# A change to a kernel

A Trainium2 kernel in raw Bass. Each change is traced through the code before it is run; then its result is given, and at the end why.

## The inputs

From the reference program:

~~~python
kernel_name = 'mk_conv_seq_d2_conv_nchw512_r4_c5bf84'
~~~

The reference program's inputs, by name, type and shape:

~~~text
x: float32 [8, 128, 32, 32]
L0_conv_ln1_g: float32 [128]
L0_conv_ln1_b: float32 [128]
L0_conv_in_w: float32 [384, 128]
L0_conv_in_b: float32 [384]
L0_conv_out_w: float32 [128, 128]
L0_conv_out_b: float32 [128]
L0_conv_ln2_g: float32 [128]
L0_conv_ln2_b: float32 [128]
L0_conv_fc1_w: float32 [256, 128]
L0_conv_fc1_b: float32 [256]
L0_conv_fc2_w: float32 [128, 256]
L0_conv_fc2_b: float32 [128]
L1_conv_wq: float32 [64, 128]
L1_conv_bq: float32 [64]
L1_conv_wk: float32 [64, 128]
L1_conv_bk: float32 [64]
L1_conv_wv: float32 [64, 128]
L1_conv_bv: float32 [64]
L1_conv_wo: float32 [128, 64]
L1_conv_bo: float32 [128]
~~~

## The kernel

This version passes the check below. Parts that the changes do not touch are left out, as marked.

~~~python
from contextlib import ExitStack
import concourse.bass as bass
from concourse import mybir
F32 = mybir.dt.float32
F32R = mybir.dt.float32r
BF16 = mybir.dt.bfloat16
ACT = mybir.ActivationFunctionType
ALU = mybir.AluOpType
AXIS_X = mybir.AxisListType.X
IMAGES, C, SIDE = 8, 128, 32
WIN = 8
KEYS = WIN * WIN
TOKENS = SIDE * SIDE
HALF = TOKENS // 2
WH = HALF // KEYS
PAIRS = WH // 2
# ... lines 17 to 19 left out
E = 64
EPS = 1e-5
SCORE_SCALE = DH ** -0.5
VB = DH + 1
Q_, K_, O_, F1_, F2_ = 0, 1, 2, 3, 5
class Loop:
    def __init__(self, eng, i):
        self.eng, self.i, self.kept = eng, i, {}
    def number(self, a, b):
        if isinstance(self.i, int):
            return a * self.i + b
        if (a, b) not in self.kept:
            self.kept[a, b] = self.eng.snap(self.i * a + b)
# ... lines 33 to 43 stand in the diff
        return self.loop.number(2 * times, times * (self.c - back + 1))
    def of_parity(self, back=0, times=1):
# ... lines 46 to 51 stand in the diff
    with ctx:
        def sb(name, shape, dt=F32):
            return ctx.enter_context(nc.sbuf_tensor(name, shape, dt))
        def sem(name):
# ... lines 56 to 62 left out
        kv_rows = sb("kv_rows", [2 * E, C])
        wo_rows = sb("wo_rows", [C, E])
        wq_rows = sb("wq_rows", [E, C])
        cols = sb("cols", [128, 16])
        G1, B1, G2, B2, INB, OUTB, FC1B, FC2B, BO, BQ = 0, 1, 2, 3, 4, 7, 8, 10, 11, 12
        kv_bias = sb("kv_bias", [128, 2 * E])
        wT = sb("wT", [128, 10, C])
# ... lines 70 to 74 left out
        fc1_b2 = sb("fc1_b2", [128, 2])
        out_b2 = sb("out_b2", [128, 1])
        head_a = sb("head_a", [128, 2])
        ident = sb("ident", [128, 128])
        neg_ident = sb("neg_ident", [128, 128], BF16)
        minus_half = sb("minus_half", [128, 4])
        table_sink = sb("table_sink", [128, 3])
        x_in = sb("x_in", [C, 2, HALF])
        x_res = sb("x_res", [C, 2, HALF])
# ... lines 84 to 104 left out
        o_tok = sb("o_tok", [128, PAIRS, C])
        o_h = sb("o_h", [C, HALF], F32R)
        o_l = sb("o_l", [C, HALF], F32R)
        y1 = sb("y1", [C, 2, HALF])
        stats2 = sb("stats2", [128, 4, 6])
        mv2 = sb("mv2", [128, 4, 2])
        rstd2 = sb("rstd2", [128, 4])
        yn_tok = sb("yn_tok", [128, 4, C])
        yn_h = sb("yn_h", [C, HALF], F32R)
        yn_l = sb("yn_l", [C, HALF], F32R)
        hid = sb("hid", [128, 2, HALF])
        hid_h = sb("hid_h", [128, 2, HALF], F32R)
        hid_l = sb("hid_l", [128, 2, HALF], F32R)
        y2 = sb("y2", [C, HALF])
        y2_h = sb("y2_h", [C, 2, HALF], F32R)
        y2_l = sb("y2_l", [C, 2, HALF], F32R)
        kv_tok = sb("kv_tok", [128, 2, 4, 2 * E])
# ... lines 122 to 133 left out
        p_a = [bank("p_a0"), bank("p_a1")]
        p_c = [bank("p_c0"), bank("p_c1")]
# ... lines 136 to 142 left out
        x_res_set = sem("x_res_set")
# ... lines 144 to 146 left out
        q_ready, q_high, q_low, k_ready, k_high, k_low = (
            sem("q_ready"), sem("q_high"), sem("q_low"), sem("k_ready"), sem("k_high"), sem("k_low"))
        v_ready, v_kept = sem("v_ready"), sem("v_kept")
# ... lines 150 to 153 left out
        attn_ready, inv_ready, o_tok_ready = sems("attn_ready", 4), sems("inv_ready", 4), sems("o_tok_ready", 4)
        oT_ready, o_high, o_low, proj_ready, y1_ready = (
            sem("oT_ready"), sem("o_high"), sem("o_low"), sem("proj_ready"), sem("y1_ready"))
        yT_ready, ln2_stats, ln2_mv, ln2_var, ln2_rstd, yn_tok_set = (
            sem("yT_ready"), sem("ln2_stats"), sem("ln2_mv"), sem("ln2_var"), sem("ln2_rstd"), sem("yn_tok_set"))
        ynT_ready, yn_high, yn_low = sem("ynT_ready"), sem("yn_high"), sem("yn_low")
        fc1_ready, hid_high, hid_full, hid_low = sems("fc1_ready", 2), sems("hid_high", 2), sems("hid_full", 2), sems("hid_low", 2)
        fc2_ready, y2_ready, y2_high, y2_low = sem("fc2_ready"), sem("y2_ready"), sem("y2_high"), sem("y2_low")
        kv_ready, kv_kept = sem("kv_ready"), sem("kv_kept")
# ... lines 163 to 168 left out
        QKV_W_LOADS, W_LOADS = 4, 16
        def col(k, n=1, rows=128):
            return cols[0:rows, k:k + n]
        def in_windows(half, v):
# ... lines 173 to 178 stand in the diff
            step_even(first, more=True, c=False)
            step_odd(first, more=True, d=False)
            with eng.Fori(1, IMAGES - 1) as i:
                body = Loop(eng, i)
                step_even(body, more=True, c=True)
                step_odd(body, more=True, d=True)
            step_even(last, more=False, c=True)
            step_odd(last, more=False, d=True)
# ... lines 187 to 189 left out
        def _(sp):
# ... lines 191 to 194 left out
            x_rows = x.rearrange("b c (h row) win -> b h c (row win)", h=2)
            def load_x(h):
                src = x_rows[h.loop.number(1, h.c // 2), h.par]
                if h.follows(2):
                    sp.wait_ge(xT_ready, h.n(2))
                if h.follows(2):
                    sp.wait_ge(x_res_set, h.n(2))
                sp.dma_start(x_in[:, h.par, :], src).then_inc(x_dma[h.par], 16)
# ... lines 203 to 224 left out
            def spread_q(h):
                sp.wait_ge(q_high, h.n())
                if h.follows(2):
                    sp.wait_ge(scoreT_ready[PAIRS - 1], h.n(2))
                for j in range(QUADS):
                    head_pair = slice(32 * j, 32 * j + 32)
                    sp.dma_start(qd_h[head_pair, h.par, j, :].bitcast(F32), q_h[head_pair, :].bitcast(F32)).then_inc(q_high_dma, 16)
                sp.wait_ge(q_low, h.n())
                for j in range(QUADS):
                    head_pair = slice(32 * j, 32 * j + 32)
                    sp.dma_start(qd_l[head_pair, h.par, j, :].bitcast(F32), q_l[head_pair, :].bitcast(F32)).then_inc(q_low_dma, 16)
            def spread_v(h):
                sp.wait_ge(v_kept, h.n())
                if h.follows(2):
                    sp.wait_ge(attn_ready[PAIRS - 1], h.n(2))
# ... lines 240 to 267 left out
            def epilogue(loop):
                store(loop, 0)
                for half in range(2):
                    sp.wait_ge(out_dma[half], 16 * IMAGES)
            images(sp, prologue, step_even, step_odd, epilogue)
        @block.gpsimd
        def _(pool):
            pool.memset(ident[:], 0.0).then_inc(ident_set, 1)
# ... lines 276 to 279 left out
            pool.tensor_scalar(neg_ident[:], ident[:], -1.0, None, ALU.mult).then_inc(const_ready, 1)
            pool.memset(minus_half[:], -0.5).then_inc(const_ready, 1)
# ... lines 282 to 289 left out
            def residual(h):
                pool.wait_ge(x_dma[h.par], h.of_parity(times=16))
                if h.follows(2):
                    pool.wait_ge(y1_ready, h.n(2))
                waited()
                for v in range(2):
                    last = pool.tensor_scalar(in_windows(x_res[:, h.par, :], v), in_rows(x_in[:, h.par, :], v),
                                              out_b2[:, 0:1], None, ALU.add)
                last.then_inc(x_res_set, 1)
            def rstd(h, mv, mv_set, var_set, out_, out_set, read):
                pool.wait_ge(mv_set, h.n())
# ... lines 301 to 309 stand in the diff
                pool.wait_ge(k_low, h.n())
                waited()
                pool.tensor_scalar(kd_l[:, h.par, :, 0, :], k_l[:].bitcast(F32).rearrange("p (win k) -> p win k", k=KEYS),
                                   head_a[:, 0:1], None, ALU.mult).then_inc(kd_low[0], 1)
            def hidden_low(h, t):
                pool.wait_ge(hid_high[t], h.n())
                pool.wait_ge(hid_full[t], h.n())
                if h.follows(1):
                    pool.wait_ge(fc2_ready, h.n(1))
# ... lines 319 to 325 stand in the diff
                rstd(h, mv2, ln2_mv, ln2_var, rstd2, ln2_rstd, yn_tok_set)
            def prologue(loop):
                rstd1_of(loop.half(0))
# ... lines 329 to 334 left out
            def step(loop, b, with_a, with_next, with_c, with_tail):
                a, next_a, c, tail = loop.half(b.c + 1), loop.half(b.c + 2), loop.half(b.c - 1), loop.half(b.c - 2)
                if with_tail:
                    y2_low_part(tail)
                if with_c:
                    rstd2_of(c)
                if with_a:
                    residual(a)
                    k_low_block(a)
                if with_next:
                    rstd1_of(next_a)
                if with_c:
                    hidden_low(c, 0)
                    hidden_low(c, 1)
            def step_even(loop, more, c):
                step(loop, loop.half(0), True, more, c, c)
# ... lines 351 to 360 stand in the diff
            def three_passes(dst, blocks, moving):
                passes = [(weight, moving_part) for (b_h, b_l), (m_h, m_l) in zip(blocks, moving)
                          for weight, moving_part in ((b_h, m_h), (b_h, m_l), (b_l, m_h))]
                for k, (weight, moving_part) in enumerate(passes):
                    last = pe.matmul(dst, weight, moving_part, start=k == 0, stop=k == len(passes) - 1)
                return last
            def weights(b):
                return wh[:, b, :], wl[:, b, :]
            def load_qkv_weights():
                pe.wait_ge(qkv_w_dma, 16 * QKV_W_LOADS)
                for k in range(3):
                    last = pe.transpose(p_score[:, C * k:C * k + C], in_w_rows[:, k, :], ident[:])
                last.then_inc(wT_ready, 1)
                pe.wait_ge(wT_kept, 1)
                for k in range(3):
                    last = pe.matmul(p_d[:, k:k + 1], wT[:, k, :], col(B1), start=True, stop=True)
                last.then_inc(bias_ready, 1)
            def load_weights():
# ... lines 379 to 381 left out
                for k, weight in enumerate(blocks):
                    pe.transpose(p_c[k // 4][:, C * (k % 4):C * (k % 4) + C], weight, ident[:])
                pe.transpose(p_c[1][0:E, 2 * C:3 * C], wo_rows[:], ident[:]).then_inc(wT_ready, 1)
            def load_biases():
# ... lines 386 to 389 left out
                pe.matmul(p_d[:, 8:9], wT[:, 3, :], qkv_b[:, 2:3], start=True, stop=True).then_inc(bias_ready, 1)
            def a_transpose(h):
                pe.wait_ge(x_dma[h.par], h.of_parity(times=16))
                if h.follows(1):
                    pe.wait_ge(v_kept, h.n(1))
# ... lines 395 to 397 left out
            def a_back(h):
# ... lines 399 to 401 left out
                if h.follows(1):
                    pe.wait_ge(k_low, h.n(1))
# ... lines 404 to 406 left out
            def a_q(h):
                pe.wait_ge(xn_high, h.n())
                pe.wait_ge(xn_low, h.n())
                three_passes(p_a[0][:], [weights(Q_)], [(xn_h[:], xn_l[:])]).then_inc(q_ready, 1)
            def a_k(h):
                pe.wait_ge(xn_full, h.n())
                three_passes(p_a[1][:], [weights(K_)], [(xn_h[:], xn_l[:])]).then_inc(k_ready, 1)
# ... lines 414 to 420 left out
            def b_score(h, p):
                if p == 0:
                    pe.wait_ge(q_high_dma, h.n(times=16 * QUADS))
                    pe.wait_ge(kd_high[0], h.n())
                    pe.wait_ge(kd_high[1], h.n())
                    if h.follows(1):
                        pe.wait_ge(max_ready[PAIRS - 1], h.n(1))
# ... lines 428 to 435 left out
            def b_scoreT(h, p):
                pe.wait_ge(max_wide_ready[p], h.n())
                if p == 0:
                    pe.wait_ge(q_low_dma, h.n(times=16 * QUADS))
                    pe.wait_ge(kd_low[0], h.n())
                    pe.wait_ge(kd_low[1], h.n())
                    if h.follows(1):
                        pe.wait_ge(probs_ready[PAIRS - 1], h.n(1))
# ... lines 444 to 449 left out
                for win in range(2):
                    window = 2 * p + win
                    for k, (kd, qd) in enumerate(((kd_h, qd_h), (kd_h, qd_l), (kd_l, qd_h))):
                        last = pe.matmul(dst[:, win], kd[:, h.par, window], qd[:, h.par, :, KEYS * window:KEYS * (window + 1)],
                                         start=False, stop=win == 1 and k == 2, skip_group_check=True)
                last.then_inc(scoreT_ready[p], 1)
            def b_attn(h, p):
                pe.wait_ge(probs_ready[p], h.n())
                if p == 0:
                    pe.wait_ge(v_dma, h.n(times=16 * 4))
                    if h.follows(1):
                        pe.wait_ge(o_tok_ready[PAIRS - 1], h.n(1))
                else:
                    pe.wait_ge(o_tok_ready[p - 1], h.n())
                for win in range(2):
                    for j in range(QUADS):
                        last = pe.matmul(p_attn[64 * win:64 * win + 64, 2 * VB * j:2 * VB * (j + 1)],
                                         probs[:, p % 2, win, j, :],
                                         vd[:, h.par, 2 * p + win, :, :, j].rearrange("row a d -> row (a d)"),
# ... lines 469 to 496 stand in the diff
                pe.wait_ge(yn_low, h.n())
# ... lines 498 to 519 stand in the diff
                    tile = kv_tok[:, n // 4, n % 4]
                    last = pe.matmul(p_d[0:E, 0:E], tile[:, E:2 * E], tile[:, 0:E], start=n == 0, stop=n == 7)
                last.then_inc(kvT_ready, 1)
            def d_bT(loop, c):
                pe.wait_ge(kvT_kept, loop.image(c))
                pe.sem_inc(pe_waits, 1)
                pe.matmul(p_d[0:E, 0:C], kvT[:], wT[0:E, 9, :], start=True, stop=True).then_inc(bT_ready, 1)
            def d_mT(loop, c):
                pe.wait_ge(bT_kept, loop.image(c))
                pe.matmul(p_d[:, 0:C], wq_rows[:], bT[:], start=True, stop=True)
                pe.matmul(p_d[:, C:C + 1], bT[:], col(BQ, rows=E), start=True, stop=True).then_inc(mT_ready, 1)
            def d_final(loop, c, half, dst):
                if half == 0:
# ... lines 533 to 539 stand in the diff
            def prologue(loop):
                a = loop.half(0)
                pe.wait_ge(ident_set, 2)
# ... lines 543 to 547 left out
                a_k(a)
                a_v(a)
                load_weights()
# ... lines 551 to 557 stand in the diff
                    c_transpose(c)
                if with_a:
                    a_back(a)
                b_score(b, 1)
                b_scoreT(b, 0)
                if with_c:
                    c_project(c)
                b_score(b, 2)
                if with_tail:
                    c_fc2(tail)
                b_attn(b, 0)
                if with_c:
                    c_yT(c)
                if with_a:
                    a_q(a)
                if with_tail:
                    c_kv(tail)
                b_scoreT(b, 1)
                b_score(b, 3)
                if with_d:
                    d_kvT(loop, -1)
                if with_a:
                    a_k(a)
                b_attn(b, 1)
                if with_a:
                    a_v(a)
                if with_d:
                    d_bT(loop, -1)
                b_scoreT(b, 2)
                if with_c:
                    c_back(c)
                if with_d:
# ... lines 590 to 599 stand in the diff
                if with_d:
                    d_final(loop, -1, 1, p_d)
                b_attn(b, 3)
# ... lines 603 to 621 stand in the diff
                d_final(loop, 0, 0, p_d)
                pe.wait_ge(v_kept, 2 * IMAGES)
                d_final(loop, 0, 1, p_a[0])
            images(pe, prologue, step_even, step_odd, epilogue)
        @block.scalar
        def _(act):
            def load_exp_table(h):
                if h.follows(1):
                    act.wait_ge(exp_table, h.n(1))
                act.activation(table_sink[:, 0:1], ident[:, 0:1], ACT.Exp).then_inc(exp_table, 1)
            def load_silu_table(h):
                if h.follows(1):
                    act.wait_ge(silu_table, h.n(1))
                act.activation(table_sink[:, 1:2], ident[:, 0:1], ACT.Silu).then_inc(silu_table, 1)
# ... lines 636 to 645 left out
            def a_q(h):
                act.wait_ge(q_ready, h.n())
                if h.follows(1):
                    act.wait_ge(q_high_dma, h.n(1, times=16 * QUADS))
                act.activation(q_h[:], p_a[0][:], ACT.Identity, bias=qkv_b[:, 0:1]).then_inc(q_high, 1)
            def a_k(h):
# ... lines 652 to 656 left out
                act.activation(k_h[:], p_a[1][:], ACT.Identity, bias=qkv_b[:, 1:2]).then_inc(k_high, 1)
            def a_k_block(h, a):
                if h.follows(2):
                    act.wait_ge(scoreT_ready[PAIRS - 1], h.n(2))
                act.wait_ge(k_high, h.n())
                act.activation(kd_h[:, h.par, :, a, :], k_h[:].bitcast(F32).rearrange("p (win k) -> p win k", k=KEYS),
                               ACT.Copy, scale=head_a[:, a:a + 1]).then_inc(kd_high[a], 1)
            def a_k_low_block(h):
                if h.follows(2):
                    act.wait_ge(scoreT_ready[PAIRS - 1], h.n(2))
                act.wait_ge(k_low, h.n())
                act.activation(kd_l[:, h.par, :, 1, :], k_l[:].bitcast(F32).rearrange("p (win k) -> p win k", k=KEYS),
                               ACT.Copy, scale=head_a[:, 1:2]).then_inc(kd_low[1], 1)
            def a_v(h):
                act.wait_ge(v_ready, h.n())
                if h.follows(1):
                    act.wait_ge(v_dma, h.n(1, times=16 * 4))
                act.activation(v_tok[:], p_a[0][:], ACT.Copy).then_inc(v_kept, 1)
            def b_exp(h, p):
# ... lines 676 to 681 left out
                act.activation(probs[:, p % 2], p_scoreT[:].rearrange("row (win j q) -> row win j q", win=2, j=QUADS),
                               ACT.Exp, scale=SCORE_SCALE).then_inc(probs_ready[p], 1)
            def b_widen(h, p):
                act.wait_ge(max_ready[p], h.n())
                act.wait_ge(scoreT_ready[p - 2], h.n())
                act.activation(max_wide[:, p % 2], row_max[:, p % 2].unsqueeze(2).to_broadcast([128, HEADS, KEYS]),
                               ACT.Copy).then_inc(max_wide_ready[p], 1)
            def c_y2(h):
# ... lines 690 to 714 stand in the diff
                    act.wait_ge(out_dma[half], loop.image(c - 1, times=16))
                for v in range(2):
                    last = act.activation(in_rows(out_sb[:, half, :], v), in_windows(p_d[:], v), ACT.Identity,
                                          bias=d_col[:, 0:1])
                last.then_inc(fin_kept[half], 1)
            def prologue(loop):
                a = loop.half(0)
                act.wait_ge(ident_set, 2)
                act.activation(table_sink[:, 2:3], ident[:, 0:1], ACT.Exp)
# ... lines 724 to 726 left out
                a_q(a)
                a_k(a)
                a_k_block(a, 0)
# ... lines 730 to 736 stand in the diff
                    a_xn(a)
                b_exp(b, 0)
                b_widen(b, 2)
                if with_tail:
                    c_y2(tail)
                if with_a:
                    a_q(a)
                b_exp(b, 1)
                if with_a:
                    a_k(a)
                    a_k_block(a, 0)
                    a_v(a)
                b_widen(b, 3)
# ... lines 750 to 755 stand in the diff
                    d_out(loop, -1, 0)
                if with_a:
                    a_k_low_block(a)
                b_exp(b, 3)
                load_silu_table(b)
# ... lines 761 to 780 stand in the diff
        def _(dve):
            dve.memset(qd_h[:, 0].bitcast(F32), 0.0).then_inc(q_zero_set[0], 1)
            dve.memset(qd_l[:, 0].bitcast(F32), 0.0).then_inc(q_zero_set[0], 1)
            dve.wait_ge(ident_set, 2)
            heads = ident[:].rearrange("p (j a d) -> p a j d", j=QUADS, a=2)
            for a in range(2):
                dve.tensor_reduce(head_a[:, a:a + 1], heads[:, a], mybir.AxisListType.XY, ALU.add).then_inc(const_ready, 1)
            def load_qkv_weights():
                dve.wait_ge(wT_ready, 1)
                dve.tensor_copy(wT[:, 0:3, :], p_score[:, 0:3 * C]).then_inc(wT_kept, 1)
                dve.wait_ge(wT_kept, 1)
                dve.tensor_scalar(w_full[:, Q_:K_ + 1, :], wT[:, 0:2, :], col(G1), None, ALU.mult)
                dve.tensor_scalar(wv_cols[:].rearrange("p (a d j) -> p a d j", a=2, d=DH),
                                  wT[:, 2, :].rearrange("p (j a d) -> p a d j", j=QUADS, a=2), col(G1), None, ALU.mult
# ... lines 795 to 798 left out
                dve.tensor_tensor(wl[:, 0:2], w_full[:, 0:2], wh[:, 0:2].bitcast(F32), ALU.subtract).then_inc(w_ready, 1)
                dve.wait_ge(bias_ready, 1)
                dve.tensor_tensor(qkv_b[:], p_d[:, 0:3], col(INB, 3), ALU.add).then_inc(bias_kept, 1)
            def load_weights():
                dve.wait_ge(wT_ready, 2)
                dve.tensor_copy(wT[:, 3:7, :], p_c[0][:])
                dve.tensor_copy(wT[0:E, 9, :], p_c[1][0:E, 2 * C:3 * C])
                dve.tensor_copy(wT[:, 7:9, :], p_c[1][:, 0:2 * C]).then_inc(wT_kept, 1)
            def load_biases():
                dve.wait_ge(bias_ready, 2)
                dve.tensor_tensor(fc1_b2[:], p_d[:, 3:5], col(FC1B, 2), ALU.add)
                dve.tensor_tensor(out_b2[:], p_d[:, 8:9], col(OUTB), ALU.add).then_inc(ob_kept, 1)
            def split_weights():
                dve.wait_ge(wT_kept, 2)
                dve.tensor_copy(w_full[:, O_, :], wT[:, 3, :])
                dve.tensor_scalar(w_full[:, F1_:F1_ + 2, :], wT[:, 4:6, :], col(G2), None, ALU.mult)
                dve.tensor_copy(w_full[:, F2_:F2_ + 2, :], wT[:, 6:8, :]).then_inc(w_scaled, 1)
                dve.wait_ge(w_scaled, 2)
                dve.tensor_copy(wh[:, 2:7], w_full[:, 2:7]).then_inc(w_high, 1)
                dve.wait_ge(w_high, 2)
# ... lines 819 to 839 stand in the diff
            def a_stats(h):
                statistics(h, p_a[0], xT_ready, stats1, ln1_stats, mv1, ln1_mv, xn_tok_set)
            def a_norm(h):
                normalise(h, xn_tok, p_a[0], mv1, rstd1, ln1_rstd, xn_tok_set, xnT_ready)
            def a_xn(h):
# ... lines 845 to 847 left out
                for v in range(2):
                    last = dve.tensor_tensor(in_windows(xn_l[:], v), in_rows(p_a[1][:], v),
                                             in_windows(xn_h[:].bitcast(F32), v), ALU.subtract)
                last.then_inc(xn_low, 1)
            def a_q(h):
                dve.wait_ge(q_high, h.n())
                if h.follows(1):
                    dve.wait_ge(q_low_dma, h.n(1, times=16 * QUADS))
                dve.scalar_tensor_tensor(q_l[:], p_a[0][:], qkv_b[:, 0:1], q_h[:].bitcast(F32),
                                         ALU.add, ALU.subtract).then_inc(q_low, 1)
            def a_k(h):
# ... lines 859 to 863 left out
                dve.scalar_tensor_tensor(k_l[:], p_a[1][:], qkv_b[:, 1:2], k_h[:].bitcast(F32),
                                         ALU.add, ALU.subtract).then_inc(k_low, 1)
            def b_max(h, p):
# ... lines 867 to 872 left out
                dve.tensor_reduce(row_max[:, p % 2], p_score[:].rearrange("row (h k) -> row h k", h=HEADS), AXIS_X, ALU.max
                                  ).then_inc(max_ready[p], 1)
            def b_widen_first(h, p):
# ... lines 876 to 878 left out
                dve.tensor_copy(max_wide[:, p], row_max[:, p].unsqueeze(2).to_broadcast([128, HEADS, KEYS])
                                ).then_inc(max_wide_ready[p], 1)
            def b_norm(h, p):
# ... lines 882 to 885 left out
                heads = p_attn[:, 0:HEADS * VB].rearrange("row (h d) -> row h d", h=HEADS)
                dve.reciprocal(inv_sum[:], heads[:, :, DH]).then_inc(inv_ready[p], 1)
                dve.wait_ge(inv_ready[p], h.n())
                dve.tensor_tensor(o_tok[:, p, :].rearrange("row (h d) -> row h d", h=HEADS), heads[:, :, 0:DH],
                                  inv_sum[:].unsqueeze(2).to_broadcast([128, HEADS, DH]), ALU.mult
                                  ).then_inc(o_tok_ready[p], 1)
            def c_o(h):
# ... lines 893 to 924 stand in the diff
            def d_bT(loop, c):
                dve.wait_ge(bT_ready, loop.image(c))
                dve.tensor_copy(bT[:], p_d[0:E, 0:C]).then_inc(bT_kept, 1)
            def d_mT(loop, c):
# ... lines 929 to 933 left out
                dve.tensor_tensor(mT[:], p_d[:, 0:C], ident[:], ALU.add).then_inc(mT_kept, 1)
                dve.tensor_tensor(d_col[:], p_d[:, C:C + 1], col(BO), ALU.add).then_inc(d_kept, 1)
                dve.wait_ge(mT_kept, loop.image(c))
                dve.tensor_copy(m_h[:], mT[:]).then_inc(m_high, 1)
                dve.wait_ge(m_high, loop.image(c))
                dve.tensor_tensor(m_l[:], mT[:], m_h[:].bitcast(F32), ALU.subtract).then_inc(m_low, 1)
            def hidden_low(h, t):
# ... lines 941 to 947 stand in the diff
                for v in range(2):
                    last = dve.tensor_scalar(in_rows(out_sb[:, 1, :], v), in_windows(p_a[0][:], v), d_col[:, 0:1],
                                             None, ALU.add)
                last.then_inc(fin_kept[1], 1)
            def prologue(loop):
# ... lines 953 to 957 left out
                a_q(a)
                a_k(a)
                a_stats(loop.half(1))
# ... lines 961 to 967 stand in the diff
                if with_c:
                    c_o(c)
                b_max(b, 1)
                b_widen_first(b, 1)
                if with_c:
                    c_y1(c)
                b_max(b, 2)
                if with_a:
                    a_xn(a)
                if with_tail:
                    c_y2(tail)
                b_norm(b, 0)
                if not with_c:
                    split_weights()
                if with_c:
                    c_stats(c)
                if with_a:
                    a_q(a)
                if with_tail:
                    c_kv(tail)
                b_max(b, 3)
                if with_d:
                    d_kvT(loop, -1)
                if with_c:
                    c_norm(c)
                if with_a:
                    a_k(a)
                if with_d:
                    d_bT(loop, -1)
                b_norm(b, 1)
                if with_d:
                    d_mT(loop, -1)
                if with_next:
# ... lines 1001 to 1027 stand in the diff
                d_out_last(loop)
            images(dve, prologue, step_even, step_odd, epilogue)
_INS = ['x', 'L0_conv_ln1_g', 'L0_conv_ln1_b', 'L0_conv_in_w', 'L0_conv_in_b', 'L0_conv_out_w', 'L0_conv_out_b',
        'L0_conv_ln2_g', 'L0_conv_ln2_b', 'L0_conv_fc1_w', 'L0_conv_fc1_b', 'L0_conv_fc2_w', 'L0_conv_fc2_b',
        'L1_conv_wq', 'L1_conv_bq', 'L1_conv_wk', 'L1_conv_bk', 'L1_conv_wv', 'L1_conv_bv', 'L1_conv_wo', 'L1_conv_bo']
def kernel(**inputs):
# ... lines 1034 to 1042 left out
    args.append(nc.dram_tensor("out", (IMAGES, C, SIDE, SIDE), F32, kind="ExternalOutput").ap())
# ... lines 1044 to 1046 left out
~~~

## The check

Each version is built for the chip and then run in the instruction-level simulator with its race detector on. The run must end, and the outputs must be finite and agree with the reference within bounds. A version can fail by a data race, a semaphore race, a deadlock, NaN or inf, wrong values, a read of memory that it has not written, or a refusal by the build. The simulator fills memory that was never written with NaN and refuses most reads of bytes that still belong to an earlier tile.

## Change 1, to the kernel above

~~~diff
--- before.py
+++ after.py
@@ -33,11 +33,15 @@
         return self.kept[a, b]
     def half(self, c):
         return Half(self, c)
+    def halves(self, c):
+        both = self.number(2, 2 * c + 2)
+        return both + 1 if isinstance(self.i, int) and self.i + c == IMAGES - 1 else both
     def image(self, c, times=1):
         return self.number(times, times * (c + 1))
     def follows(self, c):
         return not isinstance(self.i, int) or self.i + c >= 0
 class Half:
+    tiles, cols, early = range(4), slice(0, HALF), False
     def __init__(self, loop, c):
         self.loop, self.c, self.par = loop, c, c % 2
     def n(self, back=0, times=1):
@@ -46,6 +50,13 @@
         return self.loop.number(times, times * ((self.c - back) // 2 + 1))
     def follows(self, back):
         return not isinstance(self.loop.i, int) or 2 * self.loop.i + self.c - back >= 0
+class Part(Half):
+    def __init__(self, loop, part):
+        super().__init__(loop, 1)
+        self.part, self.early = part, part == 0
+        self.tiles, self.cols = range(2 * part, 2 * part + 2), slice(part * HALF // 2, (part + 1) * HALF // 2)
+    def n(self, back=0, times=1):
+        return times * (2 * IMAGES - back + (0 if back else self.part))
 def build(nc, x, ln1_g, ln1_b, in_w, in_b, out_w, out_b, ln2_g, ln2_b, fc1_w, fc1_b, fc2_w, fc2_b,
           wq, bq, wk, bk, wv, bv, wo, bo, out):
     ctx = ExitStack()
@@ -173,6 +184,8 @@
             return half.rearrange("p (v win row c) -> p v win row c", v=2, win=4, row=WIN)[:, v]
         def in_rows(half, v):
             return half.rearrange("p (v row win c) -> p v win row c", v=2, row=WIN, win=4)[:, v]
+        def c_banks(h):
+            return p_a if h.early else p_c
         def images(eng, prologue, step_even, step_odd, epilogue):
             prologue(Loop(eng, 0))
             first, last = Loop(eng, 0), Loop(eng, IMAGES - 1)
@@ -301,9 +314,10 @@
                 if h.follows(1):
                     pool.wait_ge(read, h.n(1))
                 waited()
-                pool.tensor_scalar(out_[:], mv[:, :, 1], EPS, None, ALU.add).then_inc(var_set, 1)
+                tiles = slice(h.tiles[0], h.tiles[-1] + 1)
+                pool.tensor_scalar(out_[:, tiles], mv[:, tiles, 1], EPS, None, ALU.add).then_inc(var_set, 1)
                 pool.wait_ge(var_set, h.n())
-                pool.tensor_tensor(out_[:], out_[:], minus_half[:], ALU.pow).then_inc(out_set, 1)
+                pool.tensor_tensor(out_[:, tiles], out_[:, tiles], minus_half[:, tiles], ALU.pow).then_inc(out_set, 1)
             def k_low_block(h):
                 if h.follows(2):
                     pool.wait_ge(scoreT_ready[PAIRS - 1], h.n(2))
@@ -319,7 +333,7 @@
                 pool.tensor_tensor(hid_l[:, t], hid[:, t], hid_h[:, t].bitcast(F32), ALU.subtract).then_inc(hid_low[t], 1)
             def y2_low_part(h):
                 pool.wait_ge(y2_high, h.n())
-                pool.tensor_tensor(y2_l[:, h.par], y2[:], y2_h[:, h.par].bitcast(F32), ALU.subtract).then_inc(y2_low, 1)
+                pool.tensor_tensor(y2_l[:, h.par, h.cols], y2[:, h.cols], y2_h[:, h.par, h.cols].bitcast(F32), ALU.subtract).then_inc(y2_low, 1)
             def rstd1_of(h):
                 rstd(h, mv1, ln1_mv, ln1_var, rstd1, ln1_rstd, xn_tok_set)
             def rstd2_of(h):
@@ -351,10 +365,12 @@
             def step_odd(loop, more, d):
                 step(loop, loop.half(1), more, more, True, d)
             def epilogue(loop):
-                c = loop.half(1)
-                rstd2_of(c)
+                early, late = Part(loop, 0), Part(loop, 1)
+                rstd2_of(early)
                 y2_low_part(loop.half(0))
-                y2_low_part(c)
+                rstd2_of(late)
+                y2_low_part(early)
+                y2_low_part(late)
             images(pool, prologue, step_even, step_odd, epilogue)
         @block.tensor
         def _(pe):
@@ -469,28 +485,31 @@
                                          start=True, stop=True)
                 last.then_inc(attn_ready[p], 1)
             def c_transpose(h):
-                pe.wait_ge(o_tok_ready[PAIRS - 1], h.n())
+                pe.wait_ge(o_tok_ready[h.tiles[-1]], h.loop.half(h.c).n())
+                if h.early:
+                    pe.wait_ge(v_kept, 2 * IMAGES)
+                    pe.wait_ge(k_low, 2 * IMAGES)
                 if h.follows(1):
                     pe.wait_ge(hid_high[0], h.n(1))
                 if h.follows(1):
                     pe.wait_ge(hid_full[0], h.n(1))
-                for p in range(PAIRS):
-                    last = pe.transpose(p_c[0][:, C * p:C * p + C], o_tok[:, p, :], ident[:])
+                for t in h.tiles:
+                    last = pe.transpose(c_banks(h)[0][:, C * t:C * t + C], o_tok[:, t, :], ident[:])
                 last.then_inc(oT_ready, 1)
             def c_project(h):
                 pe.wait_ge(o_high, h.n())
                 pe.wait_ge(o_low, h.n())
                 pe.wait_ge(w_ready, 2)
-                three_passes(p_c[0][:], [weights(O_)], [(o_h[:], o_l[:])]).then_inc(proj_ready, 1)
+                three_passes(c_banks(h)[0][:, h.cols], [weights(O_)], [(o_h[:, h.cols], o_l[:, h.cols])]).then_inc(proj_ready, 1)
             def c_yT(h):
                 pe.wait_ge(y1_ready, h.n())
-                for t in range(4):
-                    last = pe.transpose(p_c[0][:, C * t:C * t + C], y1[:, h.par, C * t:C * t + C], ident[:])
+                for t in h.tiles:
+                    last = pe.transpose(c_banks(h)[0][:, C * t:C * t + C], y1[:, h.par, C * t:C * t + C], ident[:])
                 last.then_inc(yT_ready, 1)
             def c_back(h):
                 pe.wait_ge(yn_tok_set, h.n())
-                for t in range(4):
-                    last = pe.transpose(p_c[0][:, C * t:C * t + C], yn_tok[:, t, :], ident[:])
+                for t in h.tiles:
+                    last = pe.transpose(c_banks(h)[0][:, C * t:C * t + C], yn_tok[:, t, :], ident[:])
                 last.then_inc(ynT_ready, 1)
             def c_fc1(h, t):
                 pe.wait_ge(yn_high, h.n())
@@ -498,22 +517,23 @@
                 if t == 1:
                     if h.follows(1):
                         pe.wait_ge(kv_kept, h.n(1))
-                three_passes(p_c[t][:], [weights(F1_ + t)], [(yn_h[:], yn_l[:])]).then_inc(fc1_ready[t], 1)
+                three_passes(c_banks(h)[t][:, h.cols], [weights(F1_ + t)], [(yn_h[:, h.cols], yn_l[:, h.cols])]
+                             ).then_inc(fc1_ready[t], 1)
             def c_fc2(h):
                 pe.wait_ge(hid_high[0], h.n())
                 pe.wait_ge(hid_low[0], h.n())
                 pe.wait_ge(hid_high[1], h.n())
                 pe.wait_ge(hid_low[1], h.n())
-                three_passes(p_c[1][:], [weights(F2_), weights(F2_ + 1)],
-                             [(hid_h[:, t], hid_l[:, t]) for t in range(2)]).then_inc(fc2_ready, 1)
+                three_passes(c_banks(h)[1][:, h.cols], [weights(F2_), weights(F2_ + 1)],
+                             [(hid_h[:, t, h.cols], hid_l[:, t, h.cols]) for t in range(2)]).then_inc(fc2_ready, 1)
             def c_kv(h):
                 pe.wait_ge(y2_ready, h.n())
-                for t in range(4):
-                    last = pe.matmul(p_c[1][:, C * t:C * t + C], y2[:, C * t:C * t + C], wT[:, 8, :],
+                for t in h.tiles:
+                    last = pe.matmul(c_banks(h)[1][:, C * t:C * t + C], y2[:, C * t:C * t + C], wT[:, 8, :],
                                      start=True, stop=True)
                 last.then_inc(kv_ready, 1)
             def d_kvT(loop, c):
-                pe.wait_ge(kv_kept, loop.number(2, 2 * c + 2))
+                pe.wait_ge(kv_kept, loop.halves(c))
                 if loop.follows(c - 1):
                     pe.wait_ge(fin_kept[1], loop.image(c - 1))
                 for n in range(8):
@@ -533,7 +553,7 @@
                     pe.wait_ge(m_high, loop.image(c))
                     pe.wait_ge(m_low, loop.image(c))
                     pe.wait_ge(d_kept, loop.image(c))
-                    pe.wait_ge(y2_low, loop.number(2, 2 * c + 2))
+                    pe.wait_ge(y2_low, loop.halves(c))
                 elif dst is p_d:
                     pe.wait_ge(fin_kept[0], loop.image(c))
                 three_passes(dst[:], [(m_h[:], m_l[:])], [(y2_h[:, half], y2_l[:, half])]).then_inc(fin_ready[half], 1)
@@ -551,7 +571,7 @@
                 a_transpose(loop.half(1))
                 load_biases()
                 pe.wait_ge(const_ready, 4)
-            def step(loop, b, with_a, with_next, with_c, with_tail, with_d):
+            def step(loop, b, with_a, with_next, with_c, with_tail, with_d, with_last=False):
                 a, next_a, c, tail = loop.half(b.c + 1), loop.half(b.c + 2), loop.half(b.c - 1), loop.half(b.c - 2)
                 b_score(b, 0)
                 if with_c:
@@ -590,10 +610,14 @@
                     d_mT(loop, -1)
                 if with_next:
                     a_transpose(next_a)
+                if with_last:
+                    c_transpose(Part(loop, 0))
                 b_attn(b, 2)
                 if with_d:
                     d_final(loop, -1, 0, p_d)
                 b_scoreT(b, 3)
+                if with_last:
+                    c_project(Part(loop, 0))
                 if with_c:
                     c_fc1(c, 0)
                     c_fc1(c, 1)
@@ -603,19 +627,25 @@
             def step_even(loop, more, c):
                 step(loop, loop.half(0), True, more, c, c, False)
             def step_odd(loop, more, d):
-                step(loop, loop.half(1), more, more, True, d, d)
+                step(loop, loop.half(1), more, more, True, d, d, not more)
             def epilogue(loop):
-                c = loop.half(1)
-                c_transpose(c)
-                c_project(c)
+                early, late = Part(loop, 0), Part(loop, 1)
+                c_yT(early)
+                c_transpose(late)
                 c_fc2(loop.half(0))
-                c_yT(c)
+                c_project(late)
                 c_kv(loop.half(0))
-                c_back(c)
-                c_fc1(c, 0)
-                c_fc1(c, 1)
-                c_fc2(c)
-                c_kv(c)
+                c_back(early)
+                c_yT(late)
+                c_fc1(early, 0)
+                c_fc1(early, 1)
+                c_back(late)
+                c_fc2(early)
+                c_fc1(late, 0)
+                c_fc1(late, 1)
+                c_kv(early)
+                c_fc2(late)
+                c_kv(late)
                 d_kvT(loop, 0)
                 d_bT(loop, 0)
                 d_mT(loop, 0)
@@ -690,25 +720,27 @@
                 act.wait_ge(y2_ready, h.n())
                 if h.follows(2):
                     act.wait_ge(fin_ready[h.par], h.of_parity(2))
-                act.activation(y2_h[:, h.par], y2[:], ACT.Copy).then_inc(y2_high, 1)
+                act.activation(y2_h[:, h.par, h.cols], y2[:, h.cols], ACT.Copy).then_inc(y2_high, 1)
             def c_o(h):
                 act.wait_ge(oT_ready, h.n())
                 if h.follows(1):
                     act.wait_ge(proj_ready, h.n(1))
-                act.activation(o_h[:], p_c[0][:], ACT.Copy).then_inc(o_high, 1)
+                act.activation(o_h[:, h.cols], c_banks(h)[0][:, h.cols], ACT.Copy).then_inc(o_high, 1)
             def c_yn(h):
                 act.wait_ge(ynT_ready, h.n())
                 if h.follows(1):
                     act.wait_ge(fc1_ready[1], h.n(1))
-                act.activation(yn_h[:], p_c[0][:], ACT.Copy).then_inc(yn_high, 1)
+                act.activation(yn_h[:, h.cols], c_banks(h)[0][:, h.cols], ACT.Copy).then_inc(yn_high, 1)
             def c_silu(h, t):
                 act.wait_ge(fc1_ready[t], h.n())
                 if h.follows(1):
                     act.wait_ge(fc2_ready, h.n(1))
                 if h.follows(1):
                     act.wait_ge(hid_low[t], h.n(1))
-                act.activation(hid_h[:, t], p_c[t][:], ACT.Silu, bias=fc1_b2[:, t:t + 1]).then_inc(hid_high[t], 1)
-                act.activation(hid[:, t], p_c[t][:], ACT.Silu, bias=fc1_b2[:, t:t + 1]).then_inc(hid_full[t], 1)
+                act.activation(hid_h[:, t, h.cols], c_banks(h)[t][:, h.cols], ACT.Silu, bias=fc1_b2[:, t:t + 1]
+                               ).then_inc(hid_high[t], 1)
+                act.activation(hid[:, t, h.cols], c_banks(h)[t][:, h.cols], ACT.Silu, bias=fc1_b2[:, t:t + 1]
+                               ).then_inc(hid_full[t], 1)
             def d_out(loop, c, half):
                 act.wait_ge(fin_ready[half], loop.image(c))
                 if loop.follows(c - 1):
@@ -730,7 +762,7 @@
                 a_k_block(a, 1)
                 a_k_low_block(a)
                 a_v(a)
-            def step(loop, b, with_a, with_next, with_c, with_tail, with_d):
+            def step(loop, b, with_a, with_next, with_c, with_tail, with_d, with_last=False):
                 a, next_a, c, tail = loop.half(b.c + 1), loop.half(b.c + 2), loop.half(b.c - 1), loop.half(b.c - 2)
                 load_exp_table(b)
                 if with_a:
@@ -750,6 +782,8 @@
                 b_exp(b, 2)
                 if with_c:
                     c_yn(c)
+                if with_last:
+                    c_o(Part(loop, 0))
                 if with_a:
                     a_k_block(a, 1)
                 if with_d:
@@ -761,20 +795,26 @@
                 if with_c:
                     c_silu(c, 0)
                     c_silu(c, 1)
-                c_o(b)
+                if not with_last:
+                    c_o(b)
                 if with_d:
                     d_out(loop, -1, 1)
             def step_even(loop, more, c):
                 step(loop, loop.half(0), True, more, c, c, False)
             def step_odd(loop, more, d):
-                step(loop, loop.half(1), more, more, True, d, d)
+                step(loop, loop.half(1), more, more, True, d, d, not more)
             def epilogue(loop):
-                c = loop.half(1)
+                early, late = Part(loop, 0), Part(loop, 1)
+                c_o(late)
                 c_y2(loop.half(0))
-                c_yn(c)
-                c_silu(c, 0)
-                c_silu(c, 1)
-                c_y2(c)
+                c_yn(early)
+                c_silu(early, 0)
+                c_silu(early, 1)
+                c_yn(late)
+                c_y2(early)
+                c_silu(late, 0)
+                c_silu(late, 1)
+                c_y2(late)
                 d_out(loop, 0, 0)
             images(act, prologue, step_even, step_odd, epilogue)
         @block.vector
@@ -819,21 +859,21 @@
                 dve.tensor_tensor(wl[:, 2:7], w_full[:, 2:7], wh[:, 2:7].bitcast(F32), ALU.subtract).then_inc(w_ready, 1)
             def statistics(h, src, ready, stats, stats_set, mv, mv_set, read):
                 dve.wait_ge(ready, h.n())
-                for t in range(4):
+                for t in h.tiles:
                     last = dve.bn_stats(stats[:, t, :], src[:, C * t:C * t + C])
                 last.then_inc(stats_set, 1)
                 if h.follows(1):
                     dve.wait_ge(read, h.n(1))
                 dve.wait_ge(stats_set, h.n())
                 dve.sem_inc(dve_waits, 1)
-                for t in range(4):
+                for t in h.tiles:
                     last = dve.bn_aggr(mv[:, t, :], stats[:, t, :])
                 last.then_inc(mv_set, 1)
             def normalise(h, dst, src, mv, rstd, rstd_set, done, read):
                 dve.wait_ge(rstd_set, h.n())
                 if h.follows(1):
                     dve.wait_ge(read, h.n(1))
-                for t in range(4):
+                for t in h.tiles:
                     last = dve.tensor_scalar(dst[:, t, :], src[:, C * t:C * t + C], mv[:, t, 0:1], rstd[:, t:t + 1],
                                              ALU.subtract, ALU.mult)
                 last.then_inc(done, 1)
@@ -893,32 +933,36 @@
                 dve.wait_ge(o_high, h.n())
                 if h.follows(1):
                     dve.wait_ge(proj_ready, h.n(1))
-                dve.tensor_tensor(o_l[:], p_c[0][:], o_h[:].bitcast(F32), ALU.subtract).then_inc(o_low, 1)
+                dve.tensor_tensor(o_l[:, h.cols], c_banks(h)[0][:, h.cols], o_h[:, h.cols].bitcast(F32), ALU.subtract).then_inc(o_low, 1)
             def c_y1(h):
                 dve.wait_ge(proj_ready, h.n())
-                dve.wait_ge(x_res_set, h.n())
+                dve.wait_ge(x_res_set, h.loop.half(h.c).n())
                 if h.follows(2):
                     dve.wait_ge(y2_ready, h.n(2))
-                dve.tensor_tensor(y1[:, h.par], p_c[0][:], x_res[:, h.par, :], ALU.add).then_inc(y1_ready, 1)
+                dve.tensor_tensor(y1[:, h.par, h.cols], c_banks(h)[0][:, h.cols], x_res[:, h.par, h.cols], ALU.add
+                                  ).then_inc(y1_ready, 1)
             def c_stats(h):
-                statistics(h, p_c[0], yT_ready, stats2, ln2_stats, mv2, ln2_mv, yn_tok_set)
+                statistics(h, c_banks(h)[0], yT_ready, stats2, ln2_stats, mv2, ln2_mv, yn_tok_set)
             def c_norm(h):
-                normalise(h, yn_tok, p_c[0], mv2, rstd2, ln2_rstd, yn_tok_set, ynT_ready)
+                normalise(h, yn_tok, c_banks(h)[0], mv2, rstd2, ln2_rstd, yn_tok_set, ynT_ready)
             def c_yn(h):
                 dve.wait_ge(yn_high, h.n())
-                dve.tensor_tensor(yn_l[:], p_c[0][:], yn_h[:].bitcast(F32), ALU.subtract).then_inc(yn_low, 1)
+                dve.tensor_tensor(yn_l[:, h.cols], c_banks(h)[0][:, h.cols], yn_h[:, h.cols].bitcast(F32), ALU.subtract).then_inc(yn_low, 1)
             def c_y2(h):
                 dve.wait_ge(fc2_ready, h.n())
                 if h.follows(1):
                     dve.wait_ge(y2_low, h.n(1))
                 dve.wait_ge(y1_ready, h.n())
-                dve.scalar_tensor_tensor(y2[:], p_c[1][:], col(FC2B), y1[:, h.par], ALU.add, ALU.add).then_inc(y2_ready, 1)
+                dve.scalar_tensor_tensor(y2[:, h.cols], c_banks(h)[1][:, h.cols], col(FC2B), y1[:, h.par, h.cols],
+                                         ALU.add, ALU.add).then_inc(y2_ready, 1)
             def c_kv(h):
                 dve.wait_ge(kv_ready, h.n())
                 if h.follows(2):
                     dve.wait_ge(kvT_ready, h.of_parity(2))
-                dve.tensor_tensor(kv_tok[:, h.par], p_c[1][:].rearrange("row (t e) -> row t e", t=4),
-                                  kv_bias[:].unsqueeze(1).to_broadcast([128, 4, 2 * E]), ALU.add).then_inc(kv_kept, 1)
+                tiles = slice(h.tiles[0], h.tiles[-1] + 1)
+                dve.tensor_tensor(kv_tok[:, h.par, tiles], c_banks(h)[1][:].rearrange("row (t e) -> row t e", t=4)[:, tiles],
+                                  kv_bias[:].unsqueeze(1).to_broadcast([128, len(h.tiles), 2 * E]), ALU.add
+                                  ).then_inc(kv_kept, 1)
             def d_kvT(loop, c):
                 dve.wait_ge(kvT_ready, loop.image(c))
                 dve.tensor_scalar(kvT[:], p_d[0:E, 0:E], 1.0 / TOKENS, None, ALU.mult).then_inc(kvT_kept, 1)
@@ -941,7 +985,7 @@
                 dve.wait_ge(hid_high[t], h.n())
                 dve.wait_ge(hid_full[t], h.n())
                 dve.wait_ge(fc2_ready, h.n(1))
-                dve.tensor_tensor(hid_l[:, t], hid[:, t], hid_h[:, t].bitcast(F32), ALU.subtract).then_inc(hid_low[t], 1)
+                dve.tensor_tensor(hid_l[:, t, h.cols], hid[:, t, h.cols], hid_h[:, t, h.cols].bitcast(F32), ALU.subtract).then_inc(hid_low[t], 1)
             def d_out_last(loop):
                 dve.wait_ge(fin_ready[1], loop.image(0))
                 dve.wait_ge(out_dma[1], loop.image(-1, times=16))
@@ -961,7 +1005,7 @@
                 load_weights()
                 load_biases()
                 a_norm(loop.half(1))
-            def step(loop, b, with_a, with_next, with_c, with_tail, with_d):
+            def step(loop, b, with_a, with_next, with_c, with_tail, with_d, with_last=False):
                 a, next_a, c, tail = loop.half(b.c + 1), loop.half(b.c + 2), loop.half(b.c - 1), loop.half(b.c - 2)
                 b_max(b, 0)
                 b_widen_first(b, 0)
@@ -1001,27 +1045,38 @@
                     a_stats(next_a)
                 if with_c:
                     c_yn(c)
+                if with_last:
+                    c_o(Part(loop, 0))
                 b_norm(b, 2)
+                if with_last:
+                    c_y1(Part(loop, 0))
                 if with_next:
                     a_norm(next_a)
                 b_norm(b, 3)
             def step_even(loop, more, c):
                 step(loop, loop.half(0), True, more, c, c, False)
             def step_odd(loop, more, d):
-                step(loop, loop.half(1), more, more, True, d, d)
+                step(loop, loop.half(1), more, more, True, d, d, not more)
             def epilogue(loop):
-                c = loop.half(1)
-                c_o(c)
-                c_y1(c)
+                early, late = Part(loop, 0), Part(loop, 1)
+                c_stats(early)
+                c_o(late)
                 c_y2(loop.half(0))
-                c_stats(c)
+                c_norm(early)
+                c_y1(late)
                 c_kv(loop.half(0))
-                c_norm(c)
-                c_yn(c)
-                hidden_low(c, 0)
-                hidden_low(c, 1)
-                c_y2(c)
-                c_kv(c)
+                c_yn(early)
+                c_stats(late)
+                hidden_low(early, 0)
+                hidden_low(early, 1)
+                c_norm(late)
+                c_yn(late)
+                c_y2(early)
+                c_kv(early)
+                hidden_low(late, 0)
+                hidden_low(late, 1)
+                c_y2(late)
+                c_kv(late)
                 d_kvT(loop, 0)
                 d_bT(loop, 0)
                 d_mT(loop, 0)
~~~

### Trace

1. Hunks in diff order.
- `Loop.halves(c)`: an image's half count, plus 1 for the last image.
- `Half` gains `tiles, cols, early`. `Part(Half)` is half 1 cut in two, with its own `n`.
- `c_banks(h)`: `p_a` for the early part, else `p_c`.
- Pool: `rstd` sliced by tiles, `y2_low_part` by cols, epilogue split.
- PE: `c_transpose`, `c_project`, `c_yT`, `c_back`, `c_fc1`, `c_fc2` and `c_kv` work on parts. `d_kvT` and `d_final` use `halves`. The step gains `with_last`, which calls `c_transpose(Part 0)` and `c_project(Part 0)`. The epilogue is interleaved.
- ACT: `c_y2`, `c_o`, `c_yn` and `c_silu` sliced. `c_o(Part 0)` enters the last step in place of `c_o(b)`, and the epilogue is split.
- DVE: statistics, norm, `c_o`, `c_y1`, `c_yn`, `c_y2`, `c_kv` and `hidden_low` sliced. `c_o` and `c_y1` of Part 0 enter the last step, and the epilogue is split.

2. Count arithmetic. IMAGES is 8. An ordinary half gives `2*times*i + times*(c - back + 1)`: half 0 of i=7 gives 15, and half 1 gives 16. `Part.n()` gives 16 for part 0 and 17 for part 1. `Part.n(1)` gives 15 for both, and `Part.n(2)` gives 14. Semaphores raised per part therefore end at 17. `halves(0)` at i=7 gives 2*7+2+1 = 17. In the last odd step `halves(-1)` has i + c = 6, so it gives 14, the two halves of each of seven images. Both targets match their producers.

3. Semaphores not raised per part. Does anything wait for 17 on a semaphore that stops at 16? `o_tok_ready[h.tiles[-1]]` is waited with `h.loop.half(h.c).n()` = 16, and `x_res_set` likewise in `c_y1`. Both are raised 16 times, once per half. The early part waits on `o_tok_ready[1]`. Since `b_norm(b, 0)` and `b_norm(b, 1)` precede the new DVE calls, this wait can be met.

4. Bank choice for early. `c_transpose(early)` writes `p_a[0]` columns 0:256. The last projection users of that bank are `a_q` and `a_v` of half 15, done in the even step of i=7. `pe.wait_ge(v_kept, 2 * IMAGES)` asks for 16 and `k_low` asks for 16, and both are produced from that even step (`a` = half(1)). These waits can be met and they release `p_a[0]` and `p_a[1]`.

5. The other waits of `c_transpose(early)`. The diff keeps as context
`if h.follows(1): pe.wait_ge(hid_high[0], h.n(1))` and the same for `hid_full[0]`. `Part` does not override `follows`, so 2*7 + 1 - 1 = 14 >= 0 is true, and the target is 15. Which half makes `hid_high[0]` reach 15? Only `c_silu(h, 0)` increments it in the printed lines, once per half. The 15th increment is thus for half 0 of i=7.

6. Where that half's silu stands. In `step_odd(last, more=False, ...)`, b is half(1), so `c = loop.half(b.c - 1)` = half(0), with n() = 15. `c_silu(c, 0)` on ACT begins with `act.wait_ge(fc1_ready[t], h.n())`, meaning `fc1_ready[0] >= 15`. PE raises `fc1_ready[0]` to 15 in `c_fc1(c, 0)` of the same step.

7. Order in the PE stream for that step: `c_back(c)`, `d_mT`, no `a_transpose` (more is False), then `if with_last: c_transpose(Part(loop, 0))`, `b_attn(b, 2)`, `d_final`, `b_scoreT(b, 3)`, `c_project(Part(loop, 0))`, and only then `c_fc1(c, 0)`. The waits at the head of `c_transpose` sit in PE's own instruction stream in front of that matmul. Could an earlier PE instruction already have supplied count 15? The preceding even step has c = half(-1), count 14. `c_fc2(tail)` in this step waits for 14 too. So `hid_high[0]` stands at 14.

8. Could the PE queue pass the wait? The Trainium skill's TensorE page allows only LDWEIGHTS to be pulled ahead, while matmuls start and complete in program order. The matmuls of `c_fc1(c, 0)` lie behind the blocked wait and the transposes after it. The cycle is closed: PE waits for `hid_high[0] >= 15`, ACT's `c_silu(c, 0)` needs `fc1_ready[0] >= 15`, and PE would supply that only past its wait.

9. What else stalls. ACT reaches `c_o(Part 0)`, waiting on `oT_ready >= 16`, which the blocked transposes would give. ACT is therefore held even before its silu. DVE finishes `c_yn(c)` and then waits on `o_high >= 16`. Neither engine has another route to the increment.

10. Does the old order show the same shape? Formerly half 15's transpose was in the epilogue, after `c_fc1(c, 0)` of the last step, so target 15 was reachable. For ordinary halves `c_transpose(c)` opens the step and its n(1) refers to the previous step's silu. Only the moved early call names a silu issued later.

11. Remaining places, briefly. Late `c_transpose` writes `p_c[0]` with the same 15 targets and follows `c_fc1(half 0)`, so it would be met. `c_project(early)` and its readers keep within `p_a[0]` with an `o_high`/`o_low` chain. `c_kv(early)` writes `p_a[1]` after `y2_ready >= 16`, following the read in `c_y2(early)`. `d_final(loop, 0, 1, p_a[0])` comes after `d_kvT`, which needs `kv_kept` 17, and that lies behind the early silu readers.

12. Anything failing sooner? For ordinary halves `tiles` is `range(4)` and `cols` is `slice(0, HALF)`, so earlier images access the same bytes in the same order. `Part` objects first act in the last odd step. New operands there are plain column slices of legal buffers: F32R tiles from SBUF into PSUM, and `minus_half[:, tiles]` inside its four columns. No refusal or earlier race appears.

13. Weighing. The stall in steps 5 to 8 is independent of timing and is the first effect of the change that can go wrong. The forecast is a deadlock in the last image's odd step, with PE held on `hid_high[0] >= 15` while its count is 14.

Verdict before the run: it deadlocks (chance of passing: 3 in 100).

### Result

The version deadlocked.

~~~text
DeadlockException: Deadlock detected!
simulate(): machine quiescent with 5 timeline(s) still parked — deadlock:
  Core 0: ACT waits for PE, PE waits for ACT.
  The program has branches, so an instruction said to be still to come may never run.
  Core 0: ACT is stuck at I-2256 (EventSemaphore, just before kernel.py:728): oT_ready (Sem175) is 15 and must be >= 16. PE I-1695 (Matmult, kernel.py:497) would add 1, but comes 2 instructions after I-1693, where PE is stuck; 1 more instruction would add to it.
  Core 0: PE is stuck at I-1693 (EventSemaphore, just before kernel.py:497): hid_high0 (Sem191) is 14 and must be >= 15. ACT I-2270 (Activation, kernel.py:740) would add 1, but comes 10 instructions after I-2256, where ACT is stuck; 2 more instructions would add to it.
  Core 0: SP is stuck at I-227 (DMACopy, kernel.py:262): fin_kept0 (Sem214) is 6 and must be >= 7. ACT I-2261 (Activation, kernel.py:749) would add 1, but comes 4 instructions after I-2256, where ACT is stuck; 1 more instruction would add to it.
  Core 0: DVE is stuck at I-2936 (EventSemaphore, just before kernel.py:936): o_high (Sem176) is 15 and must be >= 16. ACT I-2257 (Activation, kernel.py:728) would add 1, but comes 1 instruction after I-2256, where ACT is stuck; 1 more instruction would add to it.
  Core 0: PL is stuck at I-435 (EventSemaphore, just before kernel.py:333): hid_high0 (Sem191) is 14 and must be >= 15. ACT I-2270 (Activation, kernel.py:740) would add 1, but comes 10 instructions after I-2256, where ACT is stuck; 2 more instructions would add to it.
~~~

## Trying a fix

Steps 5 to 9 found this: PE I-1693 holds `hid_high0` at 14 against 15, while ACT I-2256 waits for `oT_ready` 16. The early transpose writes `p_a[0]`, so the `p_c[0]` guards `hid_high[0]` and `hid_full[0]` should bind only when `h.early` is false.

~~~diff
--- before.py
+++ after.py
@@ -490,7 +490,7 @@
                     pe.wait_ge(v_kept, 2 * IMAGES)
                     pe.wait_ge(k_low, 2 * IMAGES)
-                if h.follows(1):
+                if h.follows(1) and not h.early:
                     pe.wait_ge(hid_high[0], h.n(1))
-                if h.follows(1):
+                if h.follows(1) and not h.early:
                     pe.wait_ge(hid_full[0], h.n(1))
                 for t in h.tiles:
~~~

The early transpose keeps its waits on `o_tok_ready[1]`, `v_kept` and `k_low`, which cover its source and both `p_a` banks. ACT can then copy `o_h`, PE project, and `c_fc1(c, 0)` feed the silu. The late transpose keeps both guards at 15. The remaining early and late waits, recounted, have producers ahead of them. The risk is a second fault hidden behind the first, in the interleaved epilogue or the left-out lines. Chance of passing: 85 in 100.

The patched version passed the check.

The run confirms that no deadlock, race or wrong value is left in the simulator; the patched version was not run on a chip. The patch cures the fault: the early part drops two waits that guard `p_c[0]`, which it does not write, and the late part keeps both. It adds no order and gives up no part of the change. That `v_kept` and `k_low` cover every earlier reader of the `p_a` banks rests partly on left-out lines.

## Why change 1 failed

The deciding rule comes from the code and the message: a wait must not name an increment that depends on a later instruction of the same stream. The Trainium skill's hang page counts unsatisfiable semaphore waits among the causes of hangs, so a chip would likely hang too (not run). Before the change, the transposes of half 15 stood in the epilogue, behind `c_fc1(c, 0)` of the last step, and that order kept the same waits reachable.

The trace in hindsight. The forecast was right. Steps 5 to 8 decided it, and step 9 added the nearer block on ACT.

Step 5 says that `c_silu(h, 0)` raises the semaphore "once per half". The last half raises it twice, once per `Part`, so it would end at 17. The 15th increment is unaffected. Step 10 says that `c_transpose(c)` opens the step; on PE, `b_score(b, 0)` stands before it. Its guards still name the silu of the previous step, so the comparison holds.

The pass of the patched version supports, in simulation, steps 3, 4 and 11: the `o_tok_ready` target, the `p_a` release and the late part's waits. The full set of reads that `v_kept` and `k_low` cover rests partly on left-out lines.

To carry over. When a block is moved earlier in one engine's stream and given another PSUM bank, check each wait it carries: whether its increment depends on something that engine now issues later, and whether the wait still guards the bank being written.
